# Early preparation of the extra-block one-hot matrices in the forward and backward edge sums

A Trainium2 kernel in raw Bass, reviewed for correctness before it was run.

## The reference

~~~python
import numpy as np
import jax
import jax.numpy as jnp
def _softmax(x, axis=-1):
    return jax.nn.softmax(x, axis=axis)
def _gelu(x):
    return jax.nn.gelu(x, approximate=True)
def _silu(x):
    return jax.nn.silu(x)
def _sigmoid(x):
    return jax.nn.sigmoid(x)
def _layernorm(x, axis=-1, eps=1e-05):
    m = jnp.mean(x, axis=axis, keepdims=True)
    v = jnp.var(x, axis=axis, keepdims=True)
    return (x - m) / jnp.sqrt(v + eps)
def _scatter_add(tgt, idx, src, axis=0):
    return tgt.at[idx].add(src)
def _segment_sum(src, seg, n):
    return jax.ops.segment_sum(src, seg, n)
kernel_name = 'mk_gnn_preln_d2_gnn_r16_192b42'
def setup_inputs(seed: int=0):
    np.random.seed(seed)
    _w = jnp.asarray
    def _rec_inputs():
        import jax
        import jax.numpy as jnp
        _gk = jax.random.key(seed)
        x = -0.0006008 + 1.001 * jax.random.normal(jax.random.fold_in(_gk, 1), (3125, 256), jnp.float32)
        src = jax.random.randint(jax.random.fold_in(_gk, 2), (100000,), 0, 3125, jnp.int32)
        dst = jnp.minimum((3125 * jax.random.uniform(jax.random.fold_in(_gk, 3), (100000,)) ** 2.0).astype(jnp.int32), 49999)
        _o = jnp.argsort(dst, stable=True)
        src = src[_o]
        dst = dst[_o]
        edge_attr_64 = 0.000312547 + 1.00004 * jax.random.normal(jax.random.fold_in(_gk, 12), (100000, 64), jnp.float32)
        edge_type_16 = jax.random.randint(jax.random.fold_in(_gk, 14), (100000,), 0, 16, jnp.int32)
        return (x, src, dst, edge_attr_64, edge_type_16)
    x, src, dst, edge_attr_64, edge_type_16 = _rec_inputs()
    def _L0_gnn_setup():
        import jax, jax.numpy as jnp
        import numpy as np
        N, E, H, DE = (625, 15625, 256, 64)
        EPS = 1e-05
        def _lin_init(k, fan_in, shape):
            s = 1.0 / np.sqrt(fan_in)
            return jax.random.uniform(k, shape, jnp.float32, -s, s)
        key = jax.random.key(seed)
        ks = jax.random.split(key, 12)
        x = jax.random.normal(ks[0], (N, H), jnp.float32)
        edge_index = jax.random.randint(ks[1], (2, E), 0, N)
        edge_attr = jax.random.normal(ks[2], (E, DE), jnp.float32)
        d_in = H + DE
        W1 = _lin_init(ks[3], d_in, (d_in, H))
        b1 = _lin_init(ks[4], d_in, (H,))
        W2 = _lin_init(ks[5], H, (H, H))
        b2 = _lin_init(ks[6], H, (H,))
        Wg = _lin_init(ks[7], d_in, (d_in, H))
        bg = _lin_init(ks[8], d_in, (H,))
        gamma = jnp.ones((H,), jnp.float32)
        beta = jnp.zeros((H,), jnp.float32)
        return {'x': x, 'edge_index': edge_index, 'edge_attr': edge_attr, 'W1': W1, 'b1': b1, 'W2': W2, 'b2': b2, 'Wg': Wg, 'bg': bg, 'gamma': gamma, 'beta': beta}
    _L0_gnn_all = _L0_gnn_setup()
    _L0_gnn_in = {k: v for k, v in _L0_gnn_all.items() if k in ('W1', 'b1', 'W2', 'b2', 'Wg', 'bg', 'gamma', 'beta')}
    del _L0_gnn_all
    def _L1_gnn_setup():
        import jax, jax.numpy as jnp
        import numpy as np
        from jax.ops import segment_sum
        N_NODES = 625
        N_EDGES = 10000
        IN_FEAT = 256
        OUT_FEAT = 256
        NUM_RELS = 16
        def _inv_degree(idx, n):
            deg = segment_sum(jnp.ones(idx.shape[0], dtype=jnp.float32), idx, num_segments=n)
            return jnp.where(deg > 0, 1.0 / deg, 0.0)
        def _typed_pass(feat, W, bias, src_idx, dst_idx, etypes, norm_per_edge, n):
            proj = jnp.einsum('ni,rio->rno', feat, W)
            m = proj[etypes, src_idx] + bias
            m = m * norm_per_edge[:, None]
            return segment_sum(m, dst_idx, num_segments=n)
        key = jax.random.key(seed)
        ks = jax.random.split(key, 8)
        feat = jax.random.normal(ks[0], (N_NODES, IN_FEAT), dtype=jnp.float32)
        Wf = jax.random.normal(ks[1], (NUM_RELS, IN_FEAT, OUT_FEAT), dtype=jnp.float32)
        Wb = jax.random.normal(ks[2], (NUM_RELS, IN_FEAT, OUT_FEAT), dtype=jnp.float32)
        loop_weight = jax.random.normal(ks[3], (IN_FEAT, OUT_FEAT), dtype=jnp.float32)
        forward_bias = jnp.zeros((OUT_FEAT,), dtype=jnp.float32)
        backward_bias = jnp.zeros((OUT_FEAT,), dtype=jnp.float32)
        self_bias = jnp.zeros((OUT_FEAT,), dtype=jnp.float32)
        src = jax.random.randint(ks[4], (N_EDGES,), 0, N_NODES, dtype=jnp.int32)
        dst = jax.random.randint(ks[5], (N_EDGES,), 0, N_NODES, dtype=jnp.int32)
        etypes = jax.random.randint(ks[6], (N_EDGES,), 0, NUM_RELS, dtype=jnp.int32)
        return {'feat': feat, 'Wf': Wf, 'Wb': Wb, 'loop_weight': loop_weight, 'forward_bias': forward_bias, 'backward_bias': backward_bias, 'self_bias': self_bias, 'src': src, 'dst': dst, 'etypes': etypes, 'use_dis_weight': 0, 'drop_out': 0}
    _L1_gnn_all = _L1_gnn_setup()
    _L1_gnn_in = {k: v for k, v in _L1_gnn_all.items() if k in ('Wf', 'Wb', 'loop_weight', 'forward_bias', 'backward_bias', 'self_bias')}
    del _L1_gnn_all
    return {'x': x, 'src': src, 'dst': dst, 'edge_attr_64': edge_attr_64, 'edge_type_16': edge_type_16, 'L0_gnn_W1': _L0_gnn_in['W1'], 'L0_gnn_b1': _L0_gnn_in['b1'], 'L0_gnn_W2': _L0_gnn_in['W2'], 'L0_gnn_b2': _L0_gnn_in['b2'], 'L0_gnn_Wg': _L0_gnn_in['Wg'], 'L0_gnn_bg': _L0_gnn_in['bg'], 'L0_gnn_gamma': _L0_gnn_in['gamma'], 'L0_gnn_beta': _L0_gnn_in['beta'], 'L1_gnn_Wf': _L1_gnn_in['Wf'], 'L1_gnn_Wb': _L1_gnn_in['Wb'], 'L1_gnn_loop_weight': _L1_gnn_in['loop_weight'], 'L1_gnn_forward_bias': _L1_gnn_in['forward_bias'], 'L1_gnn_backward_bias': _L1_gnn_in['backward_bias'], 'L1_gnn_self_bias': _L1_gnn_in['self_bias']}
def reference(x, src, dst, edge_attr_64, edge_type_16, L0_gnn_W1, L0_gnn_b1, L0_gnn_W2, L0_gnn_b2, L0_gnn_Wg, L0_gnn_bg, L0_gnn_gamma, L0_gnn_beta, L1_gnn_Wf, L1_gnn_Wb, L1_gnn_loop_weight, L1_gnn_forward_bias, L1_gnn_backward_bias, L1_gnn_self_bias):
    import jax
    import jax.numpy as jnp
    def _L0_gnn_ref(x, edge_index, edge_attr, W1, b1, W2, b2, Wg, bg, gamma, beta):
        import jax, jax.numpy as jnp
        import numpy as np
        N, E, H, DE = (625, 15625, 256, 64)
        EPS = 1e-05
        def _lin_init(k, fan_in, shape):
            s = 1.0 / np.sqrt(fan_in)
            return jax.random.uniform(k, shape, jnp.float32, -s, s)
        src, dst = (edge_index[0], edge_index[1])
        ei = jnp.concatenate([x[src], edge_attr], axis=-1)
        core = jnp.maximum(ei @ W1 + b1, 0.0) @ W2 + b2
        gate = jax.nn.sigmoid(ei @ Wg + bg)
        msg = gate * core
        agg = jax.ops.segment_sum(msg, dst, num_segments=x.shape[0])
        out = agg + x
        mu = jnp.mean(out, axis=-1, keepdims=True)
        var = jnp.var(out, axis=-1, keepdims=True)
        out = (out - mu) * jax.lax.rsqrt(var + EPS) * gamma + beta
        return out
    def _L1_gnn_ref(feat, Wf, Wb, loop_weight, forward_bias, backward_bias, self_bias, src, dst, etypes, use_dis_weight, drop_out):
        import jax, jax.numpy as jnp
        import numpy as np
        from jax.ops import segment_sum
        N_NODES = 625
        N_EDGES = 10000
        IN_FEAT = 256
        OUT_FEAT = 256
        NUM_RELS = 16
        def _inv_degree(idx, n):
            deg = segment_sum(jnp.ones(idx.shape[0], dtype=jnp.float32), idx, num_segments=n)
            return jnp.where(deg > 0, 1.0 / deg, 0.0)
        def _typed_pass(feat, W, bias, src_idx, dst_idx, etypes, norm_per_edge, n):
            proj = jnp.einsum('ni,rio->rno', feat, W)
            m = proj[etypes, src_idx] + bias
            m = m * norm_per_edge[:, None]
            return segment_sum(m, dst_idx, num_segments=n)
        n = feat.shape[0]
        norm_f = _inv_degree(dst, n)[dst]
        m_forward = _typed_pass(feat, Wf, forward_bias, src, dst, etypes, norm_f, n)
        norm_b = _inv_degree(src, n)[src]
        m_backward = _typed_pass(feat, Wb, backward_bias, dst, src, etypes, norm_b, n)
        s = feat @ loop_weight
        s = s + s + self_bias
        return s + m_forward + m_backward
    edge_index = jnp.stack([src, dst])
    h = jnp.maximum(_layernorm(x, axis=-1), 0.0)
    x = x + _L0_gnn_ref(h, edge_index, edge_attr_64, L0_gnn_W1, L0_gnn_b1, L0_gnn_W2, L0_gnn_b2, L0_gnn_Wg, L0_gnn_bg, L0_gnn_gamma, L0_gnn_beta)
    h = jnp.maximum(_layernorm(x, axis=-1), 0.0)
    x = x + _L1_gnn_ref(h, L1_gnn_Wf, L1_gnn_Wb, L1_gnn_loop_weight, L1_gnn_forward_bias, L1_gnn_backward_bias, L1_gnn_self_bias, src, dst, edge_type_16, 0, 0)
    return x
_drawn_inputs = setup_inputs
def setup_inputs(seed=0):
    import zlib
    import numpy as np
    out = dict(_drawn_inputs(seed))
    spreads = {'L0_gnn_gamma': (1.0, 0.2),
     'L0_gnn_beta': (0.0, 0.1),
     'L1_gnn_forward_bias': (0.0, 0.8),
     'L1_gnn_backward_bias': (0.0, 0.8),
     'L1_gnn_self_bias': (0.0, 0.8)}
    factors = {'L0_gnn_bg': 6.03}
    for name, (base, spread) in spreads.items():
        noise = np.random.default_rng([zlib.crc32(name.encode()), seed]).standard_normal(out[name].shape)
        drawn = base * np.exp(spread * noise) if base else spread * noise
        out[name] = jnp.asarray(drawn.astype(out[name].dtype))
    for name, factor in factors.items():
        out[name] = (out[name] * factor).astype(out[name].dtype)
    return out
~~~

## The kernel before

This version passed the check below.

Parts that the change does not touch are left out, as marked.

~~~python
import concourse.bass as bass
from concourse import mybir
from contextlib import ExitStack
F32 = mybir.dt.float32
F32R = mybir.dt.float32r
I32 = mybir.dt.int32
ALU = mybir.AluOpType
ACT = mybir.ActivationFunctionType
AX = mybir.AxisListType
RMAX = bass.bass_isa.ReduceOp.max
P = 128
NODES, H, DE, RELS = 3125, 256, 64, 16
EDGES = 100000
NB = -(-NODES // P)
NPAD = NB * P
LAST = NODES - (NB - 1) * P
J = 4
SE = J * P
ST = -(-EDGES // SE)
COLS = ST * J
HK = H // P
AW = H + 2
NQ = RELS
EPS = 1e-5
NW = 12
XA = 10
GB = 5
TS = 4
OB = 6
SI = COLS // 8
# ... lines 31 to 34 left out
RG = 4
RI = P // RG
RR = COLS // RG
RP = ST // RG
GS = 4
QS = 24
RS = 12
HS = 6
RF = 8
AHEAD = 3
# ... lines 45 to 48 left out
def gnn_program(nc, x, dst_l, src_l, typ_l, ea_t, W1, b1, W2, b2, Wg, bg, gamma, beta,
                Wrel, Wl, fbias, bbias, sbias, out):
    ptab = nc.dram_tensor("ptab", (NPAD, 2 * H), F32, kind="Internal").ap()
    proj = [nc.dram_tensor(f"proj{d}", (RELS * NPAD, H), F32, kind="Internal").ap() for d in range(2)]
    sorted1 = nc.dram_tensor("sorted1", (P, COLS), F32, kind="Internal").ap()
    sorted2 = nc.dram_tensor("sorted2", (P, COLS), F32, kind="Internal").ap()
    ctx = ExitStack()
    with ctx:
        def sb(name, shape, dt=F32):
            return ctx.enter_context(nc.sbuf_tensor(name, shape, dt))
        def pb(name, shape):
            return ctx.enter_context(nc.psum_tensor(name, shape, F32))
        def sem(name):
            return ctx.enter_context(nc.semaphore(name))
# ... lines 63 to 94 left out
        onehot = sb("onehot", [P, 3, J, P])
        fa = sb("fa", [P, 10240])
        pbuf = fa[:, 0:4096].rearrange("p (a j f) -> p a j f", a=2, j=J)
        gate = fa[:, 4096:6144].rearrange("p (a j f) -> p a j f", a=2, j=J)
        ea = fa[:, 8192:8192 + SE].rearrange("p (a e) -> p a e", a=2)
        dst_i, typ_i = (fa[:, n * COLS:(n + 1) * COLS].bitcast(I32) for n in range(2))
        wbraw = fa[:, 2400:2912]
        tstage = fa[:, 4096:4096 + TS * 512].rearrange("p (a f) -> p a f", a=TS)
        scr = [fa[:, 1568:1568 + COLS], fa[:, 3072:3072 + COLS]]
        w2raw = fa[:, 7232:7744]
        wtop = fa[:, 9216:10240].rearrange("p (k f) -> p k f", k=HK)
        bias_raw = fa[0:2, 6144:6144 + 2 * H].rearrange("p (d f) -> p d f", d=2)
        bias_raw2 = fa[DE:DE + 2, 6144:6144 + H].rearrange("p (d f) -> p d f", d=1)
        gbuf = [t.rearrange("p (j f) -> p j f", j=J) for t in
                [fa[:, n * J * H:(n + 1) * J * H] for n in range(GS)]
                + [rows_a[:, :], ws[:, 1, :, :].bitcast(F32).rearrange("p c f -> p (c f)"), rows_b[:, :],
                   ws[:, 0, :, :].bitcast(F32).rearrange("p c f -> p (c f)")]]
        pstage = [fa[:, 4224 + n * 512:4736 + n * 512].rearrange("p (r f) -> p r f", r=2) for n in range(5)]
        wlraw = fa[:, 7232:7744]
        src_blk = fa[:, 7232:7232 + COLS]
        wraw = fa[:, 8192:10240].rearrange("p (a k r f) -> p a k r f", a=2, k=HK, r=2)
        wred = fa[:, 6800:6800 + 2 * ST].rearrange("p (a s) -> p a s", a=2)
        ohf = onehot[:, :, :, :].rearrange("p a j n -> p a (j n)")
        wex = [t.rearrange("p (a s) -> p a s", a=2) for t in (ohf[0:1, 1, 0:2 * ST], fa[0:1, 7624:7624 + 2 * ST])]
        wall = [t.rearrange("p (a s) -> p a s", a=2) for t in (ohf[:, 2, 0:2 * ST], fa[:, 7232:7232 + 2 * ST])]
        hr = sb("hr", [P, 16896], F32R)
        uT = hr[:, 0:4096].rearrange("p (a c h k e) -> p a c h k e", a=2, c=2, h=2, k=HK)
        eas = hr[:, 4096:5120].rearrange("p (a c e) -> p a c e", a=2, c=2)
        HALVES = (slice(0, DE), slice(DE, 2 * DE))
        msg_all = hr[:, 5120:5120 + 4 * J * AW].rearrange("p (a c j f) -> p a c j f", a=2, c=2, j=J)
        msg_counts = hr[:, 5120:5120 + 4 * J * AW].bitcast(F32).rearrange("p (a c j f) -> p a c j f", a=2, c=2, j=J)[:, :, 0, :, H:AW]
        msg = msg_all[:, :, :, :, 0:H]
        onehot0 = hr[:, 9248:9248 + 3 * SE].rearrange("p (a j n) -> p a j n", a=3, j=J)
        hT = hr[:, 0:12800].rearrange("p (c k n) -> p c k n", c=2, k=HK)
        wsp = hr[:, 12800:16896].rearrange("p (a c k f) -> p a c k f", a=2, c=2, k=HK)
        wtops = hr[:, 12800:14848].rearrange("p (c k f) -> p c k f", c=2, k=HK)
        hTt = hr[:, 14848:15872].rearrange("p (a c k n) -> p a c k n", a=2, c=2, k=HK)
        slot_iota, slot_base = srt[:, 0:P].bitcast(I32), srt[:, P:P + NB].bitcast(I32)
        raw2 = hr[:, 0:RS * J * AW].bitcast(F32).rearrange("p (a j f) -> p a j f", a=RS, j=J)
        onehot2 = [fa[:, c:c + 2 * SE].rearrange("p (j n) -> p j n", j=J) for c in (8192, 9216, 4224, 5248, 2064, 3096)]
        further_onehot = fa[:, 6272:6272 + SE].rearrange("p (j n) -> p j n", j=J)
        PARTS = ((1, 0), (0, 1), (0, 0))
        pu = pb("pu", [P, HK, SE])
        pg = pb("pg", [P, J, H])
        pc = pb("pc", [P, J, H])
        pa = pb("pa", [P, 2, SE])
        pslots = [pu[:, 0, :], pu[:, 1, :], pg[:, 0:2, :].rearrange("p j f -> p (j f)"),
                  pg[:, 2:4, :].rearrange("p j f -> p (j f)"), pc[:, 0:2, :].rearrange("p j f -> p (j f)")]
        pair_sums = [pu[:, :, :], pg[:, :, :].rearrange("p (a j) f -> p a (j f)", a=2), pa[:, :, :]]
        further_sums = pc[:, 0:2, :].rearrange("p j f -> p (j f)")
        iota_p, fbias_p = pc[:, 2, :], pc[:, 3, :]
        s_memset = sem("s_memset")
        s_x = [sem(f"s_xin{k}") for k in range(2)]
        s_wt = sem("s_wt")
        s_wthi = sem("s_wthi")
        s_wtlo = sem("s_wtlo")
        s_thi = sem("s_thi")
        s_xlast = sem("s_xlast")
        s_idx = sem("s_idx")
# ... lines 154 to 183 left out
        s_in1 = sem("s_in1")
        s_out2 = sem("s_out2")
        s_plan = sem("s_plan")
        s_gath = [[sem(f"s_gath{k}_{h}") for h in range((2, RF, RS)[k])] for k in range(3)]
        s_back = sem("s_back")
        s_ea = [sem(f"s_ea{k}") for k in range(2)]
        s_u = sem("s_u")
        s_relu = sem("s_relu")
        s_g = sem("s_g")
        s_gsum = sem("s_gsum")
        s_gate = sem("s_gate")
        s_core = sem("s_core")
        s_msg = sem("s_msg")
        s_mhi = sem("s_mhi")
        s_mlo = sem("s_mlo")
        s_oh = [sem(f"s_oh{k}") for k in range(3)]
        s_agg = [sem(f"s_agg{k}") for k in range(3)]
        s_add = [sem(f"s_add{k}") for k in range(3)]
        s_xoh = [sem(f"s_xoh{k}") for k in range(3)]
        s_xadd = [sem(f"s_xadd{k}") for k in range(3)]
        s_ones = sem("s_ones")
        s_xagg = [sem(f"s_xagg{k}") for k in range(3)]
        s_self = sem("s_self")
        s_sb = sem("s_sb")
        s_selfadd = sem("s_selfadd")
        s_zero = [sem(f"s_zero{k}") for k in range(2)]
        s_wrel = [sem(f"s_wrel{k}") for k in range(2)]
        s_proj = sem("s_proj")
        s_pev = [sem(f"s_pev{k}") for k in range(5)]
        s_pst = [sem(f"s_pst{k}") for k in range(5)]
        s_g1 = [sem(f"s_g1_{k}") for k in range(2)]
        s_mean = sem("s_mean")
        s_scale = sem("s_scale")
        s_scaled = sem("s_scaled")
        s_fterm = sem("s_fterm")
        s_final = sem("s_final")
        s_out = sem("s_out")
# ... lines 221 to 236 left out
        def supertiles(eng):
            yield 0, 0, 0
            yield 1, 1, 0
            with eng.Fori(0, ST // 2 - 1) as i:
                yield 2 * i + 2, 0, i + 1
                yield 2 * i + 3, 1, i + 1
        def windows_of(eng, k, s, n):
# ... lines 244 to 246 left out
            return [(bounded(eng, w & 31), bounded(eng, (w >> 5) & 31), (w >> 10) & 0x3FFF) for w in words]
        def bounded(eng, v):
            return eng.snap(nc.s_assert_within(v, 0, NB - 1, skip_runtime_bounds_check_because="they are blocks' numbers"))
        def quads(eng):
# ... lines 251 to 256 left out
        def _(sp):
# ... lines 258 to 268 left out
            for s, par, pair in supertiles(sp):
                if past(s, 2):
                    sp.wait_ge(s_eal, s - 1)
                sp.dma_start(ea[:, par, :], ea_t[bass.ds(s, 1), :, :].rearrange("o d e -> (o d) e")).then_inc(s_ea[par], 16)
            wv = Wrel.rearrange("(q r) (k p) f -> q p k r f", r=2, p=P)
            pv = [proj[d].rearrange("(q r b p) f -> q p b r f", r=2, b=NB, p=P) for d in range(2)]
            def load_weights(q, par):
                for kk in range(HK):
                    sp.dma_start(wraw[:, par, kk, :, :],
                                 wv[bass.ds(q, 1), :, kk, :, :].rearrange("q p r f -> (q p) r f")).then_inc(s_wrel[par], 16)
            def store_projections(q, d):
                for b in range(NB):
# ... lines 281 to 293 left out
            load_weights(1, 1)
            sp.wait_ge(s_add[0], ST)
            sp.dma_start(wlraw.rearrange("p (k f) -> p k f", k=HK), Wl.rearrange("(k p) f -> p k f", p=P)).then_inc(s_w2, 16)
            with sp.Fori(0, NQ // 4) as i:
# ... lines 298 to 301 left out
            for g in range(RG):
                sp.dma_start(key[g * RI:(g + 1) * RI, :].rearrange("i (k r) -> i k r", r=RR),
                             sorted1.rearrange("(k i) (g r) -> g i k r", i=RI, r=RR)[g]).then_inc(s_in1, 16)
            with sp.Fori(NQ // 4, NQ // 4 + 2) as i:
                relations(i, 1)
            sp.wait_ge(s_sort, T2)
            sp.dma_start(sorted2, srt[:, :]).then_inc(s_out2, 16)
            sp.wait_ge(s_out2, 16)
            for g in range(RG):
                for q in range(P // RI):
                    sp.dma_start(key[q * RI:(q + 1) * RI, g * J * RP:(g + 1) * J * RP].rearrange("i (s j) -> i s j", j=J),
                                 sorted2.rearrange("(g i) (s q j) -> g q i s j", i=RI, q=P // RI, j=J)[g, q]).then_inc(s_back, 16)
            with sp.Fori(NQ // 4 + 2, NQ // 2 - 1) as i:
                relations(i, 1)
            relations(NQ // 2 - 1, 1, last=True)
# ... lines 317 to 319 left out
                sp.wait_ge(s_final, b + OB)
                sp.dma_start(out[b * P:(b + OB) * P, :].rearrange("(b p) f -> p b f", p=P), res[:, b:b + OB, :]).then_inc(s_out, 16)
            sp.wait_ge(s_final, NB)
            sp.dma_start(out[(NB - 1) * P:NODES, :], res[0:LAST, NB - 1, :]).then_inc(s_out, 16)
            sp.wait_ge(s_out, 16 * ((NB - 1) // OB + 1))
        @block.gpsimd
        def _(pool):
            nc.gpsimd.iota(slot_iota, pattern=[[1, P]], base=0, channel_multiplier=0)
            nc.gpsimd.iota(slot_base, pattern=[[P, NB]], base=0, channel_multiplier=0)
            nc.gpsimd.memset(ident[:, :], 0.0).then_inc(s_pool, 1)
            pool.wait_ge(s_pool, 1)
            nc.gpsimd.affine_select(out=ident[:, :], in_=ident[:, :], compare_op=ALU.not_equal, fill=1.0,
                                    base=0, pattern=[[-1, P]], channel_multiplier=1).then_inc(s_memset, 1)
            def reduce_windows(k):
                pool.wait_ge(s_wmm[k], 1)
                nc.gpsimd.partition_all_reduce(wall[k].rearrange("p a s -> p (a s)"),
                                               wred.rearrange("p a s -> p (a s)"), P, RMAX).then_inc(s_wall[k], 1)
            for k in range(3):
                for c, more in ((s_xoh[k], 0), (s_xagg[k], 0), (s_xadd[k], 1)):
                    pool.sem_inc(c, NB + more)
            reduce_windows(0)
            for k in range(TS):
                pool.wait_ge(s_tabst[k], 16 * -(-(NB - k) // TS))
            pool.wait_ge(s_idx, 48)
            nc.gpsimd.tensor_copy(slot[:, 0:2, :].rearrange("p a j -> p (a j)"), src_t[:, 0:2 * J]).then_inc(s_plan, 1)
            pool.wait_ge(s_ready, 1)
            def gather_nodes(s, n):
                if past(s, 2):
                    pool.wait_ge(s_u, s - 1)
                    pool.wait_ge(s_gsum, s - 1)
                pool.wait_ge(s_plan, s if past(s, 2) else 1)
                pool.sem_inc(s_go, 1)
                for j in range(J):
                    if j == J // 2 and past(s, 3):
                        pool.wait_ge(s_msg, s - 2)
                        pool.sem_inc(s_go, 1)
                    pool.indirect_dma_start(pbuf[:, n % 2, j, :], None, ptab[:, :],
                                            bass.IndirectOffsetOnAxis(ap=slot[:, n, j:j + 1], axis=0)
                                            ).then_inc(s_gath[0][n % 2], 16)
                    if not isinstance(s, int) or s + 2 < ST:
                        of = s + 2 if isinstance(s, int) else pool.snap(nc.s_assert_within(s + 2, 0, ST - 1, skip_runtime_bounds_check_because="the last are left out"))
                        last = nc.gpsimd.tensor_copy(slot[:, (n + 2) % GS, j:j + 1], src_t[:, bass.ds(J * of + j, 1)])
                        if j == J - 1:
                            last.then_inc(s_plan, 1)
            for n in range(GS):
                gather_nodes(n, n)
            with pool.Fori(1, ST // GS - 1) as i:
                for n in range(GS):
                    gather_nodes(GS * i + n, n)
            for n in range(GS):
                gather_nodes(ST - GS + n, n)
            pool.wait_ge(s_zero[0], 1)
            def gather_rows(buffer, table, rows, s, landed):
                for j in range(J):
                    pool.indirect_dma_start(buffer[:, j, 0:H], None, table,
                                            bass.IndirectOffsetOnAxis(ap=rows[:, J * s + j:J * s + j + 1], axis=0)
                                            ).then_inc(landed, 16)
            for n in range(5):
                pool.wait_ge(s_pst[n], 16 * 5 * (NQ // 2))
            pool.wait_ge(s_sb, 1)
            for s in range(ST):
                if s >= RF:
                    pool.wait_ge(s_agg[1], s - RF + 2)
                if s == RF - 1:
                    pool.wait_ge(s_self, NB)
                gather_rows(gbuf[s % RF], proj[0][:, :], row_src, s, s_gath[1][s % RF])
            reduce_windows(1)
            for n in range(5):
                pool.wait_ge(s_pst[n], 16 * 5 * NQ)
            for s in range(ST):
                if s >= RS:
                    pool.wait_ge(s_agg[2], s - RS + 2)
                gather_rows(raw2[:, s % RS, :, :], proj[1][:, :], row_dst, s, s_gath[2][s % RS])
        @block.scalar
        def _(act):
# ... lines 395 to 449 left out
            def messages_high(s, par):
                act.wait_ge(s_msg, s + 1)
                if past(s, 2):
                    act.wait_ge(s_add[0], s - 1)
                nc.scalar.copy(msg[:, par, 0, :, :], gate[:, par, :, :]).then_inc(s_mhi, 1)
            def l0_quad(r, first=False, last=False):
# ... lines 456 to 511 left out
            for b in range(NB + 2):
                if b < NB:
                    if b >= 4:
                        act.wait_ge(s_mean, b - 3)
                    nc.scalar.activation(pslots[b % 4][:, 0:H], acc[:, b, 0:H], ACT.Copy, scale=inv[:, b:b + 1]).then_inc(s_scaled, 1)
                if b >= 2:
                    act.wait_ge(s_scaled, b - 1)
                    nc.scalar.copy(acc[:, b - 2, :], iota[:, 0:1].to_broadcast([P, AW])).then_inc(s_zero[1], 1)
        @block.tensor
        def _(pe):
# ... lines 522 to 604 left out
            def sum_edges(k, s, par, rows, arrived, w):
                lo, hi, wx = w
                pe.wait_ge(s_oh[k], s + 1)
                pe.wait_ge(*arrived)
                if past(s, 2):
                    pe.wait_ge(s_add[k], s - 1)
                pe.wait_ge(s_xadd[k], wx + lo + 1)
                products(k, par, par, rows).then_inc(s_agg[k], 1)
            def sum_further(k, par, rows, w):
                lo, hi, wx = w
                with pe.If(hi > lo):
                    with pe.Fori(lo + 1, hi + 1) as b:
                        pe.wait_ge(s_xadd[k], wx + b)
                        pe.wait_ge(s_xoh[k], wx + b)
                        products(k, 1 - par, 2, rows).then_inc(s_xagg[k], 1)
            def counted(par):
                return [msg_all[:, par, 0, :, :], msg[:, par, 1, :, :]]
# ... lines 622 to 626 left out
                sum_edges(k, s, n % 2, [gbuf[n]], (s_gath[k][n], 16 * J * (rnd + 1)), w)
                sum_further(k, n % 2, [gbuf[n]], w)
            def sum_backward(s, n, rnd, w):
                lo, hi, wx = w
                def products2(out, keys):
                    for j in range(J):
                        last = nc.tensor.matmul(out[:, 0:AW], keys[:, j, :], raw2[:, n, j, :], start=(j == 0), stop=(j == J - 1))
                    return last
                pe.wait_ge(s_oh[2], s + 1)
                pe.wait_ge(s_gath[2][n], 16 * J * (rnd + 1))
                if past(s, 3):
                    pe.wait_ge(s_add[2], s - 2)
                for c in range(2):
                    last = products2(pair_sums[n % 3][:, c, :], onehot2[n % HS][:, :, c * P:(c + 1) * P])
                last.then_inc(s_agg[2], 1)
                with pe.If(hi > lo + 1):
                    with pe.Fori(lo + 2, hi + 1) as b:
                        pe.wait_ge(s_xadd[2], wx + b)
                        pe.wait_ge(s_xoh[2], wx + b)
                        products2(further_sums, further_onehot).then_inc(s_xagg[2], 1)
            edge_products(0, 0, 0)
            edge_products(1, 1, 0)
            pe.wait_ge(s_split, 1)
            core_bias(0)
            core(0, 0)
            pe.wait_ge(s_win[0], 1)
            def l0_pair(i, first=False):
                w = ([None] if first else []) + windows_of(pe, 0, 2 * i - 3 + first, 3 - first)
                for u in range(2):
                    edge_products(2 * i + u, u, i)
                    if w[u] is not None:
                        sum_messages_further(1 - u, w[u])
                    core(2 * i - 1 + u, 1 - u)
                    sum_messages(2 * i - 2 + u, u, w[u + 1])
            l0_pair(1, first=True)
            with pe.Fori(2, ST // 2) as i:
                l0_pair(i)
            w = windows_of(pe, 0, ST - 3, 3)
# ... lines 665 to 728 left out
        def _(dve):
# ... lines 730 to 794 left out
            def store_table(b):
                dve.wait_ge(s_tab, b + 1)
                if b >= TS:
                    dve.wait_ge(s_tabst[b % TS], 16 * (b // TS))
                nc.vector.tensor_tensor(tstage[:, b % TS, :], pu[:, b % 2, :], brow[:, :], ALU.add).then_inc(s_tabc, 1)
            dst_blk, key_i = row_src[:, :], key[:, :].bitcast(I32)
            def edge_blocks():
# ... lines 802 to 849 left out
            def add_gathered(s, par, pair):
                dve.wait_ge(s_g, s + 1)
                dve.wait_ge(s_gath[0][par], 16 * J * (pair + 1))
                if past(s, 2):
                    dve.wait_ge(s_mlo, s - 1)
                nc.vector.tensor_tensor(gate[:, par, :, :], pg[:, :, :], pbuf[:, par, :, H:2 * H], ALU.add).then_inc(s_gsum, 1)
            def features_low(s, par):
                dve.wait_ge(s_eah, s + 1)
                nc.vector.tensor_tensor(eas[:, par, 1, :], ea[:, par, :], eas[:, par, 0, :], ALU.subtract).then_inc(s_eal, 1)
            def relu_low(s, par):
                dve.wait_ge(s_relu, s + 1)
                nc.vector.scalar_tensor_tensor(out=uT[:, par, 1, :, :, :].rearrange("p h k e -> p h (k e)"), in0=pu[:, :, :], scalar=0.0,
                                               in1=uT[:, par, 0, :, :, :].rearrange("p h k e -> p h (k e)"),
                                               op0=ALU.max, op1=ALU.subtract).then_inc(s_ulo, 1)
            def one_hot(k, s, par, keys, w):
                lo, hi, wx = w
                if past(s, 2):
                    dve.wait_ge(s_agg[k], s - 1)
                compare(k, par, lo, s, keys).then_inc(s_oh[k], 1)
            def compare(k, at, b, s, keys):
                return match_nodes((onehot0, onehot)[k][:, at, :, :], iota_p[:, 0:P] if k else iota[:, :], b, s, keys)
            def match_nodes(out, numbers, b, s, keys):
                _, _, width = out.shape
                return nc.vector.scalar_tensor_tensor(out=out, in0=numbers.unsqueeze(1).to_broadcast([P, J, width]), scalar=base[:, bass.ds(b, 1)],
                                                      in1=keys[:, bass.ds(J * s, J)].unsqueeze(2).to_broadcast([P, J, width]),
                                                      op0=ALU.add, op1=ALU.is_equal)
            def messages(s, par):
                dve.wait_ge(s_core, s + 1)
                dve.wait_ge(s_gate, s + 1)
                nc.vector.tensor_tensor(gate[:, par, :, :], gate[:, par, :, :], pc[:, :, :], ALU.mult).then_inc(s_msg, 1)
            def messages_low(s, par):
                dve.wait_ge(s_mhi, s + 1)
                if past(s, 2):
                    dve.wait_ge(s_add[0], s - 1)
                nc.vector.tensor_tensor(msg[:, par, 1, :, :], gate[:, par, :, :], msg[:, par, 0, :, :],
                                        ALU.subtract).then_inc(s_mlo, 1)
            def add_sums(k, s, par, keys, width, w):
                lo, hi, wx = w
                def add_block(b):
                    dve.wait_ge(s_add[k], s + 1)
                    dve.wait_ge(s_xadd[k], wx + b)
                    dve.wait_ge(s_xagg[k], wx + b)
                    t = acc[:, bass.ds(b, 1), 0:width].rearrange("p o f -> p (o f)")
                    nc.vector.tensor_tensor(t, t, pa[:, 1 - par, 0:width], ALU.add).then_inc(s_xadd[k], 1)
                with dve.If(hi > lo):
                    compare(k, 2, bounded(dve, lo + 1), s, keys).then_inc(s_xoh[k], 1)
                dve.wait_ge(s_xadd[k], wx + lo + 1)
                if past(s, 1):
                    dve.wait_ge(s_add[k], s)
                dve.wait_ge(s_agg[k], s + 1)
                t = acc[:, bass.ds(lo, 1), 0:width].rearrange("p o f -> p (o f)")
                nc.vector.tensor_tensor(t, t, pa[:, par, 0:width], ALU.add).then_inc(s_add[k], 1)
                with dve.If(hi > lo):
                    with dve.If(hi > lo + 1):
                        with dve.Fori(lo + 2, hi + 1) as b:
                            add_block(b - 1)
                            compare(k, 2, b, s, keys).then_inc(s_xoh[k], 1)
                    add_block(hi)
            def compare2(s, n, w):
                lo, hi, wx = w
                if past(s, HS):
                    dve.wait_ge(s_agg[2], s - HS + 1)
                match_nodes(onehot2[n], iota_p, lo, s, src_f).then_inc(s_oh[2], 1)
            def add2(s, n, w):
                lo, hi, wx = w
                first = dve.snap(nc.s_assert_within(lo, 0, NB - 2, skip_runtime_bounds_check_because="the windows are kept two blocks wide"))
                dve.wait_ge(s_xadd[2], wx + lo + 2)
                if past(s, 1):
                    dve.wait_ge(s_add[2], s)
                dve.wait_ge(s_agg[2], s + 1)
                t = acc[:, bass.ds(first, 2), :]
                nc.vector.tensor_tensor(t, t, pair_sums[n % 3][:, :, 0:AW], ALU.add).then_inc(s_add[2], 1)
                with dve.If(hi > lo + 1):
                    with dve.Fori(lo + 2, hi + 1) as b:
                        dve.wait_ge(s_xadd[2], wx + b)
                        match_nodes(further_onehot, iota_p[:, 0:P], b, s, src_f).then_inc(s_xoh[2], 1)
                        dve.wait_ge(s_add[2], s + 1)
                        dve.wait_ge(s_xagg[2], wx + b)
                        t = acc[:, bass.ds(b, 1), :].rearrange("p o f -> p (o f)")
                        nc.vector.tensor_tensor(t, t, further_sums[:, 0:AW], ALU.add).then_inc(s_xadd[2], 1)
            def add_first(s, par, w):
                lo, hi, wx = w
                dve.wait_ge(s_xadd[0], wx + lo + 1)
                if past(s, 1):
                    dve.wait_ge(s_add[0], s)
                dve.wait_ge(s_agg[0], s + 1)
                t = acc[:, bass.ds(lo, 1), 0:AW].rearrange("p o f -> p (o f)")
                nc.vector.tensor_tensor(t, t, pa[:, par, 0:AW], ALU.add).then_inc(s_add[0], 1)
                with dve.If(hi > lo):
                    compare(0, 2, bounded(dve, lo + 1), s, dst_f).then_inc(s_xoh[0], 1)
            def add_further(s, par, w):
                lo, hi, wx = w
                def add_block(b):
                    dve.wait_ge(s_add[0], s + 1)
                    dve.wait_ge(s_xadd[0], wx + b)
                    dve.wait_ge(s_xagg[0], wx + b)
                    t = acc[:, bass.ds(b, 1), 0:AW].rearrange("p o f -> p (o f)")
                    nc.vector.tensor_tensor(t, t, pa[:, 1 - par, 0:AW], ALU.add).then_inc(s_xadd[0], 1)
                with dve.If(hi > lo):
                    with dve.If(hi > lo + 1):
                        with dve.Fori(lo + 2, hi + 1) as b:
                            add_block(b - 1)
                            compare(0, 2, b, s, dst_f).then_inc(s_xoh[0], 1)
                    add_block(hi)
            def add_beta(b0, b1_):
                part = res[:, b0:b1_, :]
                link(nc.vector.tensor_tensor(part, part, beta_b[:, :].unsqueeze(1).to_broadcast([P, b1_ - b0, H]), ALU.add))
            add_beta(0, NB // 2 + 1)
            features_low(0, 0)
# ... lines 959 to 1000 left out
            add_further(ST - 1, 1, w[2])
            dve.wait_ge(s_xadd[0], w[2][2] + w[2][1] + 1)
            dve.wait_ge(s_add[0], ST)
            def inverse_degrees():
                link(nc.vector.tensor_scalar(inv[:, :], acc[:, :, H], 1.0, None, ALU.max))
# ... lines 1006 to 1050 left out
            inverse_degrees()
            nc.vector.memset(acc[:, :, :], 0.0).then_inc(s_zero[0], 1)
            nc.vector.tensor_tensor(res[:, :, :], res[:, :, :], sbias_b[:, :].unsqueeze(1).to_broadcast([P, NB, H]),
                                    ALU.add).then_inc(s_sb, 1)
            dve.wait_ge(s_zero[0], 1)
            dve.wait_ge(s_sb, 1)
# ... lines 1057 to 1065 left out
            def keep_sorted(before, it, n):
                if not isinstance(it, int):
                    it = dve.snap(nc.s_assert_within(it, 0, SI - n, skip_runtime_bounds_check_because="the callers see to it"))
                dve.wait_ge(s_sort, before)
                nc.vector.tensor_copy(srt[:, bass.ds(8 * it, 8 * n)], tops[:, 0:8 * n]).then_inc(s_sort, 1)
            def sort_relation(q):
                before = (2 * S1 + 1) * q
# ... lines 1073 to 1095 left out
            for q in range(2):
                sort_relation(q)
            with dve.Fori(1, NQ // 4) as i:
                forward_relations(i)
            sort_rest()
            def order_by_source():
                dve.wait_ge(s_back, 16 * RG * (P // RI))
                key_i, blk_i = key[:, :].bitcast(I32), src_blk.bitcast(I32)
                link(nc.vector.tensor_scalar(row_dst[:, :], key_i, 16, 4095, ALU.logical_shift_right, ALU.bitwise_and))
                link(nc.vector.tensor_copy(src_f[:, :], row_dst[:, :]))
                link(nc.vector.tensor_scalar(blk_i, key_i, 23, 31, ALU.logical_shift_right, ALU.bitwise_and))
                link(nc.vector.tensor_copy(src_blk, blk_i))
                link(nc.vector.tensor_scalar(row_dst[:, :], key_i, 65535, None, ALU.bitwise_and))
                window_extremes(1, src_blk)
            def block_of(t, b):
                return t[:, bass.ds(b, 1), 0:H].rearrange("p o f -> p (o f)")
            def mean(b, done):
                nc.vector.scalar_tensor_tensor(out=res[:, b, :], in0=acc[:, b, 0:H], scalar=inv[:, b:b + 1],
                                               in1=res[:, b, :], op0=ALU.mult, op1=ALU.add).then_inc(done, 1)
            def forward_bias(b):
                return nc.vector.scalar_tensor_tensor(out=res[:, b, :], in0=fbias_p, scalar=some[:, b:b + 1],
                                                      in1=res[:, b, :], op0=ALU.mult, op1=ALU.add)
            def backward_mean():
                inverse_degrees()
                for b in range(NB):
                    mean(b, s_final)
            for b in range(NB):
                add_own(b)
            dve.wait_ge(s_selfadd, NB)
            w = windows_of(dve, 0, 0, GS)
            one_hot(1, 0, 0, dst_f, w[0])
            for n in range(1, GS):
                one_hot(1, n, n % 2, dst_f, w[n])
                add_sums(1, n - 1, 1 - n % 2, dst_f, H, w[n - 1])
            with dve.Fori(0, NQ // 4) as i:
                with dve.If(i > NQ // 4 - 2):
                    order_by_source()
                for u in range(2):
                    q = 2 * i + NQ // 2 + u
                    for m in range(QS):
                        s = 2 * QS * i + GS + QS * u + m
                        if m % GS == 0:
                            w = windows_of(dve, 0, s - 1, GS + 1)
                        if m % 2 == 1:
                            with dve.If(i < 2):
                                sort_region(i, u, m // 2)
                        one_hot(1, s, m % 2, dst_f, w[m % GS + 1])
                        add_sums(1, s - 1, 1 - m % 2, dst_f, H, w[m % GS])
                        if m == 1 and u == 0:
                            weights_low(q + 1, 1)
                        elif m == 1:
                            with dve.If(i < NQ // 4 - 1):
                                weights_low(q + 1, 0)
            w = windows_of(dve, 0, ST - 1, 1)[0]
            windows(1)
            dve.wait_ge(s_win[1], 1)
            for n in range(5):
                dve.wait_ge(s_pst[n], 16 * 5 * NQ)
            for n, w2 in enumerate(windows_of(dve, 1, 0, 2)):
                compare2(n, n, w2)
            add_sums(1, ST - 1, 1, dst_f, H, w)
            dve.wait_ge(s_xadd[1], w[2] + w[1] + 1)
            dve.wait_ge(s_add[1], ST)
            nc.vector.memset(ones_c[:, :], 1.0).then_inc(s_scale, 1)
            for b in range(NB + 2):
                if b < NB:
                    forward_bias(b).then_inc(s_fterm, 1)
                if b >= 2:
                    dve.wait_ge(s_fterm, b - 1)
                    dve.wait_ge(s_scaled, b - 1)
                    nc.vector.tensor_tensor(res[:, b - 2, :], pslots[(b - 2) % 4][:, 0:H], res[:, b - 2, :], ALU.add).then_inc(s_mean, 1)
            dve.wait_ge(s_mean, NB)
            nc.vector.memset(raw2[:, :, :, H:AW], 1.0).then_inc(s_ones, 1)
            dve.wait_ge(s_zero[1], NB)
            def backward(s0, n0, w, ahead):
                for m in range(len(w)):
                    if m + 4 < len(w):
                        compare2(s0 + m + 4, (n0 + m + 4) % HS, w[m + 4])
                    if m < len(w) - ahead:
                        add2(s0 + m, (n0 + m) % HS, w[m])
            for n, w2 in enumerate(windows_of(dve, 1, 2, 2)):
                compare2(n + 2, n + 2, w2)
            backward(0, 0, windows_of(dve, 1, 0, 2 * GS), GS)
            with dve.Fori(0, (ST - GS) // HS - 1) as i:
                backward(HS * i + GS, GS, windows_of(dve, 1, HS * i + GS, HS + GS), GS)
            w = windows_of(dve, 1, ST - HS, HS)
            backward(ST - HS, GS, w, 0)
            w = w[-1]
            dve.wait_ge(s_xadd[2], w[2] + w[1] + 1)
            dve.wait_ge(s_add[2], ST)
            backward_mean()
_INS = ['x', 'dst_l', 'src_l', 'typ_l', 'ea_t', 'W1', 'b1', 'W2', 'b2', 'Wg', 'bg', 'gamma', 'beta',
        'Wrel', 'Wl', 'fbias', 'bbias', 'sbias']
def kernel(**inputs):
# ... lines 1190 to 1212 left out
    for name in _INS:
        a = np.ascontiguousarray(named[name])
        arrays["in_" + name] = a
        args.append(nc.dram_tensor("in_" + name, a.shape, mybir.dt.from_np(a.dtype), kind="ExternalInput").ap())
    args.append(nc.dram_tensor("out_0", (NODES, H), F32, kind="ExternalOutput").ap())
# ... lines 1218 to 1221 left out
~~~

## The change

The forward and backward sums handle a window of node blocks per supertile, and blocks past the first (forward) or first two (backward) need an extra one-hot matrix that TensorE waits for. The change builds that matrix ahead of time. In the forward pass `next_block` makes it one supertile early. In the backward pass `compare2` makes the third block's matrix beside the pair's, in one of six rotating buffers. The separate semaphore `s_xoh[2]` then becomes redundant, because `s_oh[2]` and `s_xadd[2]` already carry the ordering.

~~~diff
--- before.py
+++ after.py
@@ -131,9 +131,9 @@
         hTt = hr[:, 14848:15872].rearrange("p (a c k n) -> p a c k n", a=2, c=2, k=HK)
         slot_iota, slot_base = srt[:, 0:P].bitcast(I32), srt[:, P:P + NB].bitcast(I32)
         raw2 = hr[:, 0:RS * J * AW].bitcast(F32).rearrange("p (a j f) -> p a j f", a=RS, j=J)
         onehot2 = [fa[:, c:c + 2 * SE].rearrange("p (j n) -> p j n", j=J) for c in (8192, 9216, 4224, 5248, 2064, 3096)]
-        further_onehot = fa[:, 6272:6272 + SE].rearrange("p (j n) -> p j n", j=J)
+        third_onehot = [fa[:, c:c + SE].rearrange("p (j n) -> p j n", j=J) for c in (6784, 7296, 0, 512, 1024, 1536)]
         PARTS = ((1, 0), (0, 1), (0, 0))
         pu = pb("pu", [P, HK, SE])
         pg = pb("pg", [P, J, H])
         pc = pb("pc", [P, J, H])
@@ -198,9 +198,9 @@
         s_mlo = sem("s_mlo")
         s_oh = [sem(f"s_oh{k}") for k in range(3)]
         s_agg = [sem(f"s_agg{k}") for k in range(3)]
         s_add = [sem(f"s_add{k}") for k in range(3)]
-        s_xoh = [sem(f"s_xoh{k}") for k in range(3)]
+        s_xoh = [sem(f"s_xoh{k}") for k in range(2)]
         s_xadd = [sem(f"s_xadd{k}") for k in range(3)]
         s_ones = sem("s_ones")
         s_xagg = [sem(f"s_xagg{k}") for k in range(3)]
         s_self = sem("s_self")
@@ -334,10 +334,12 @@
                 pool.wait_ge(s_wmm[k], 1)
                 nc.gpsimd.partition_all_reduce(wall[k].rearrange("p a s -> p (a s)"),
                                                wred.rearrange("p a s -> p (a s)"), P, RMAX).then_inc(s_wall[k], 1)
             for k in range(3):
-                for c, more in ((s_xoh[k], 0), (s_xagg[k], 0), (s_xadd[k], 1)):
+                for c, more in ((s_xagg[k], 0), (s_xadd[k], 1)):
                     pool.sem_inc(c, NB + more)
+                if k < 2:
+                    pool.sem_inc(s_xoh[k], NB)
             reduce_windows(0)
             for k in range(TS):
                 pool.wait_ge(s_tabst[k], 16 * -(-(NB - k) // TS))
             pool.wait_ge(s_idx, 48)
@@ -641,10 +643,9 @@
                 last.then_inc(s_agg[2], 1)
                 with pe.If(hi > lo + 1):
                     with pe.Fori(lo + 2, hi + 1) as b:
                         pe.wait_ge(s_xadd[2], wx + b)
-                        pe.wait_ge(s_xoh[2], wx + b)
-                        products2(further_sums, further_onehot).then_inc(s_xagg[2], 1)
+                        products2(further_sums, third_onehot[n % HS]).then_inc(s_xagg[2], 1)
             edge_products(0, 0, 0)
             edge_products(1, 1, 0)
             pe.wait_ge(s_split, 1)
             core_bias(0)
@@ -890,10 +891,8 @@
                     dve.wait_ge(s_xadd[k], wx + b)
                     dve.wait_ge(s_xagg[k], wx + b)
                     t = acc[:, bass.ds(b, 1), 0:width].rearrange("p o f -> p (o f)")
                     nc.vector.tensor_tensor(t, t, pa[:, 1 - par, 0:width], ALU.add).then_inc(s_xadd[k], 1)
-                with dve.If(hi > lo):
-                    compare(k, 2, bounded(dve, lo + 1), s, keys).then_inc(s_xoh[k], 1)
                 dve.wait_ge(s_xadd[k], wx + lo + 1)
                 if past(s, 1):
                     dve.wait_ge(s_add[k], s)
                 dve.wait_ge(s_agg[k], s + 1)
@@ -904,12 +903,18 @@
                         with dve.Fori(lo + 2, hi + 1) as b:
                             add_block(b - 1)
                             compare(k, 2, b, s, keys).then_inc(s_xoh[k], 1)
                     add_block(hi)
+            def next_block(s, w):
+                lo, hi, wx = w
+                with dve.If(hi > lo):
+                    compare(1, 2, bounded(dve, lo + 1), s, dst_f).then_inc(s_xoh[1], 1)
             def compare2(s, n, w):
                 lo, hi, wx = w
                 if past(s, HS):
-                    dve.wait_ge(s_agg[2], s - HS + 1)
+                    dve.wait_ge(s_agg[2], s - HS + 2)
+                with dve.If(hi > lo + 1):
+                    match_nodes(third_onehot[n], iota_p[:, 0:P], bounded(dve, lo + 2), s, src_f)
                 match_nodes(onehot2[n], iota_p, lo, s, src_f).then_inc(s_oh[2], 1)
             def add2(s, n, w):
                 lo, hi, wx = w
                 first = dve.snap(nc.s_assert_within(lo, 0, NB - 2, skip_runtime_bounds_check_because="the windows are kept two blocks wide"))
@@ -918,16 +923,20 @@
                     dve.wait_ge(s_add[2], s)
                 dve.wait_ge(s_agg[2], s + 1)
                 t = acc[:, bass.ds(first, 2), :]
                 nc.vector.tensor_tensor(t, t, pair_sums[n % 3][:, :, 0:AW], ALU.add).then_inc(s_add[2], 1)
+                def add_block(b):
+                    dve.wait_ge(s_add[2], s + 1)
+                    dve.wait_ge(s_xagg[2], wx + b)
+                    t = acc[:, bass.ds(b, 1), :].rearrange("p o f -> p (o f)")
+                    nc.vector.tensor_tensor(t, t, further_sums[:, 0:AW], ALU.add).then_inc(s_xadd[2], 1)
                 with dve.If(hi > lo + 1):
-                    with dve.Fori(lo + 2, hi + 1) as b:
-                        dve.wait_ge(s_xadd[2], wx + b)
-                        match_nodes(further_onehot, iota_p[:, 0:P], b, s, src_f).then_inc(s_xoh[2], 1)
-                        dve.wait_ge(s_add[2], s + 1)
-                        dve.wait_ge(s_xagg[2], wx + b)
-                        t = acc[:, bass.ds(b, 1), :].rearrange("p o f -> p (o f)")
-                        nc.vector.tensor_tensor(t, t, further_sums[:, 0:AW], ALU.add).then_inc(s_xadd[2], 1)
+                    with dve.If(hi > lo + 2):
+                        with dve.Fori(lo + 3, hi + 1) as b:
+                            dve.wait_ge(s_xagg[2], wx + b - 1)
+                            match_nodes(third_onehot[n], iota_p[:, 0:P], b, s, src_f)
+                            add_block(b - 1)
+                    add_block(hi)
             def add_first(s, par, w):
                 lo, hi, wx = w
                 dve.wait_ge(s_xadd[0], wx + lo + 1)
                 if past(s, 1):
@@ -1123,11 +1132,13 @@
                 add_own(b)
             dve.wait_ge(s_selfadd, NB)
             w = windows_of(dve, 0, 0, GS)
             one_hot(1, 0, 0, dst_f, w[0])
+            next_block(0, w[0])
             for n in range(1, GS):
                 one_hot(1, n, n % 2, dst_f, w[n])
                 add_sums(1, n - 1, 1 - n % 2, dst_f, H, w[n - 1])
+                next_block(n, w[n])
             with dve.Fori(0, NQ // 4) as i:
                 with dve.If(i > NQ // 4 - 2):
                     order_by_source()
                 for u in range(2):
@@ -1140,8 +1151,9 @@
                             with dve.If(i < 2):
                                 sort_region(i, u, m // 2)
                         one_hot(1, s, m % 2, dst_f, w[m % GS + 1])
                         add_sums(1, s - 1, 1 - m % 2, dst_f, H, w[m % GS])
+                        next_block(s, w[m % GS + 1])
                         if m == 1 and u == 0:
                             weights_low(q + 1, 1)
                         elif m == 1:
                             with dve.If(i < NQ // 4 - 1):
~~~

## The check

The check is the build for the chip, then a run in the instruction-level simulator with its race detector on. The run must end, and the outputs must be finite and agree with the reference within bounds. The ways it can end:

A. it passes
B. a data race: two accesses to the same memory (SBUF, PSUM or DRAM) that nothing orders, a PSUM bank conflict among them
C. a semaphore race: a wait that different increments can meet, or an increment or clear that is not ordered with a wait and can change what the wait sees
D. deadlock or hang: instructions wait on each other for ever, whether the build finds the cycle, the simulator stops, or the run times out
E. NaN or inf turns up in an output or on the way
F. wrong values: finite, but they differ from the reference by more than the check allows
G. a read of memory that was never written or still holds another tile's data, or an access out of bounds
H. the build refuses the kernel: no space, an operand or instruction that the hardware rules do not allow, or a check of the builder such as low-precision accumulation
I. the chip stops the program with an error

## The review, before the run

**Reuse of `fa` by `third_onehot` (most exposed).** The six slices are 6784–7296, 7296–7808 and 0–2048 in steps of 512. `onehot2` occupies 2064–3088, 3096–4120, 4224–6272 and 8192–10240, so nothing overlaps there.
- Slots 0 and 1 are written before `add_sums(1, ST - 1, ...)`, while `gbuf[3]` (3072–4096) may still be read. They stay clear of it.
- Slots 0 and 1 do cover `wred` (6800–7192), `wall[1]` (7232–7624) and part of `wex[1]` (from 7624). `windows(1)` and `dve.wait_ge(s_win[1], 1)` come first.
- The packed words cannot live in `wex` or `wall`. Their k=0 copies lie in `onehot`, which the forward pass overwrites while it still calls `windows_of(dve, 0, ...)`.
- `pstage` ends at exactly 6784.
- Slots 2–5 reuse `gbuf[0]` and `gbuf[1]`. Their first writes follow `dve.wait_ge(s_add[1], ST)` and the `s_xadd[1]` wait.

**One-hot to TensorE, backward.** For block `lo+2` the write precedes the `onehot2` match, whose `then_inc(s_oh[2], 1)` TensorE awaits. VectorE is a strict FIFO, so that increment covers both writes. For b ≥ `lo+3`, TensorE waits on `s_xadd[2]` ≥ `wx + b`. `add_block(b - 1)` raises it, and is issued after the match for b.

**Overwriting a one-hot still being read.**
- Inside a window, `dve.wait_ge(s_xagg[2], wx + b - 1)` precedes the match.
- Across windows, `compare2` waits for `s - HS + 2`. That is the pair of s−5, issued after all further products of s−6.
- At that point `add2(s-5)` has already waited for the same count, so there is no new deadlock. For example, `compare2(6)` needs 2 and follows `add2(1)`.

**Backward counts.** `s_xadd[2]` starts at NB+1 = `wx+lo+2`, and `s_xagg[2]` at NB = `wx+lo+1`. With `hi = lo+3`:
- The product for `lo+2` brings `s_xagg[2]` to `wx+lo+2`.
- VectorE matches `lo+3`, adds `lo+2`, and `s_xadd[2]` becomes `wx+lo+3`.
- The second product follows, then `add_block(hi)`, ending at `wx+hi+1`.

With `hi = lo+2` only `add_block(hi)` runs. Both engines use the same test `hi > lo + 1`.

**`further_sums`.** TensorE may now write it before VectorE reaches `add2`. The `s_xadd[2]` wait still puts every earlier read first. Its use as the fifth projection slot ended before the `s_pst` waits that precede the first `s_oh[2]`. It is in a different bank from `iota_p`, so concurrent matching does not collide.

**Dropped `s_xadd` wait in `add2`.** The pair add waits `wx + lo + 2`, and `add_block` waits `s_add[2]` ≥ s+1. Successive further adds touch different blocks of `acc`.

**Forward `next_block`.**
- It is called for s = 0, then 1–3, then 4…195 (48·3+4+24+23 = 195): once for each s, with the matching window.
- It adds one `s_xoh[1]` increment, and the inner loop adds `hi-lo-1`.
- It follows `add_sums(s-1)`, whose `add_block(hi)` waits for the last read of `onehot[:, 2]`.
- The same position protects `pa[1 - par]`: the first-block add of s−1 has read it before `s_xoh` lets TensorE write there. The concurrent first-block add reads the other bank of `pa`.
- Every visible call of `add_sums` has k=1, and k=0 keeps its compare in `add_first`.
- The one-hot of s=195 now stays live across `windows(1)`, but `wall[1]` and `wex[1]` lie in `fa`.

**Build, bounds, numerics.**
- `bounded(dve, lo + 2)` runs only when `lo+2 <= hi`.
- Shapes are [P, 4, 128] and the dtype stays fp32.
- Sums and their order are unchanged.
- Register use rises slightly in `backward`, which holds ten windows.
- Pool no longer initialises the absent `s_xoh[2]`, and no visible user is left.

**Least trust:** slots 0 and 1 of `third_onehot` over the window scratch, since the body of `windows` is not shown.

Chances: A 0.86, B 0.05, C 0.01, D 0.02, E 0.01, F 0.02, G 0.01, H 0.02, I 0.00.

Forecast: A

## The result

The version passed the check. It also gave the right result on a Trainium2 chip.

## Which parts matter

Each of these was run through the same check:

- the change without its part at lines 202 to 340 (from `s_xoh = [sem(f"s_xoh{k}") for k in range(3)]`) of the kernel before: passed the check

## Why

The check passed, and the places taken up below have an ordering that can be read in the printed code, apart from what rests on the parts left out.

**The third block's first one-hot, backward.** `compare2` issues `match_nodes(third_onehot[n], ..., bounded(dve, lo + 2), s, src_f)` without an increment, then the pair's match with `.then_inc(s_oh[2], 1)`. TensorE waits with `pe.wait_ge(s_oh[2], s + 1)`. VectorE runs in order, so one increment is taken to cover both writes (see On a chip). Swapping the two matches could release TensorE before the third one-hot was written (not run).

**Later blocks of one window.** The loop from `lo + 3` reuses the same buffer.
- `dve.wait_ge(s_xagg[2], wx + b - 1)` holds the match until the product for b−1 has finished reading.
- The match precedes `add_block(b - 1)`, whose increment brings `s_xadd[2]` to `wx + b`, which TensorE awaits before product b.
- With `hi = lo + 3`, `s_xagg[2]` goes from `wx+lo+1` to `wx+lo+2` to `wx+lo+3`, and `s_xadd[2]` goes from `wx+lo+2` to `wx+lo+3` to `wx+lo+4`.

Calling `add_block(b - 1)` before the match would let TensorE multiply with the previous block's one-hot (not run). With the `s_xoh[2]` wait gone, this code order is what protects the read.

**Reuse across windows.** `compare2(s + 4)` is issued before `add2(s)`, so the windows s to s+4 are prepared together, five in six buffers. When `compare2(s)` writes slot s mod 6, `add2(s - 6)` has already run, and its `add_block(hi)` waited for the last product that read the slot. The wait `s - HS + 2` says the same through the pair product of s−5. VectorE passed that count in `add2(s - 5)`, so it adds no cycle. A single shared buffer, as before, would be overwritten by the next prepared window that has a third block (not run).

**`further_sums`.** TensorE can now write it before VectorE reaches `add2(s)`. `pe.wait_ge(s_xadd[2], wx + b)` still puts every earlier read first, because the increment sits on the reading add. This needs `wx` to be exact. Its computation is left out above, but the earlier version used the same `wx` in its `s_xagg[2]` wait and passed. The region is one PSUM bank and `iota_p` lies in the next.

**Forward.** `next_block(s)` follows `add_sums(s - 1)`, whose `add_block(hi)` waited for the last read of `onehot[:, 2]` and whose first-block add had read `pa[:, 1 - par]`, with the `par` of window s. The matrix moves ahead of one `one_hot` call and of the sorting or weight work between. The calls cover s = 0, 1 to 3, and 4 to 195, once each, so `s_xoh[1]` still receives hi−lo per window. Placed before `add_sums(s - 1)`, it would overwrite a one-hot that the further products of s−1 may still need (not run).

**Space.** The six slices avoid all of `onehot2`. Slot 0 starts at 6784, where `pstage` ends. Slots 0 and 1 cover window scratch after `dve.wait_ge(s_win[1], 1)`.

**The third `s_xoh`.** The version with the part at lines 202 to 340 left out also passed. Removing that semaphore and its initial increments is therefore tidying and nothing rests on it.

The runs do not show how often windows had `hi > lo + 2`, nor which waits are needed. The bodies of `windows` and the `wx` packing are left out above.

## On a chip

A simulator pass leaves open whether a later VectorE instruction's increment really covers an earlier instruction's write, as `compare2` and the loop in `add2` now assume: the Trainium skill's page "VectorE: DVE Perf Modes" reports that a following Vector instruction can see the tail of a write stale when nothing waits between them. That measurement concerns VectorE reading its own write, not TensorE reading it. The chip run stated above gave the right result, though this does not show that every timing is safe.

## The review in hindsight

The forecast was right. Two steps decided it. The first was reading the removed `s_xoh[2]` wait as two replacements: `s_oh[2]` for block `lo+2`, and for later blocks "`add_block(b - 1)` raises it, and is issued after the match for b". The second was working `hi = lo+3` through both counters with the initial values NB and NB+1.

The space check was also done with numbers, against `pstage`, `onehot2`, `gbuf` and the window scratch. It put the least trust in a region whose users are partly left out above.

One point could be sharper. For reuse across windows the review rests on the new count `s - HS + 2`. The stronger fact is that VectorE has already finished `add2(s - 6)`, including its wait for the last further product, so the slot is free by program order even without that wait (not run). The conclusion is unaffected.

## What to carry to other kernels

When a semaphore is removed because other semaphores are said to carry its order, list each read it guarded and name the increment that now stands in for it. Where this increment is on the same in-order engine as the guarded write, check that it sits on a compute instruction or a drain, not on a nop or `sem_inc` with neither a wait for the write nor an explicit drain in between, and is issued after the write, since code order may be the only protection left, and ask whether on the chip a later instruction's increment covers an earlier instruction's write. When a buffer is prepared several trips ahead, count the trips live together against the slots, and find the wait after which the last reader of a slot has finished. Work one longest case through the counters from their initial values.
